# A change to a kernel

A Trainium2 kernel in Tile. Each change is traced through the code before it is run; then its result is given, and at the end why.

## The inputs

From the reference program:

~~~python
kernel_name = 'mk_gnn_preln_d1_gnn_r8_ca77dd'
_drawn_inputs = setup_inputs
def setup_inputs(seed: int=0):
    np.random.seed(seed)
    _w = jnp.asarray
    def _rec_inputs():
        import jax
        import jax.numpy as jnp
        _gk = jax.random.key(seed)
        x = -0.000202 + 1 * jax.random.normal(jax.random.fold_in(_gk, 1), (6250, 128), jnp.float32)
        src = jax.random.randint(jax.random.fold_in(_gk, 2), (200000,), 0, 6250, jnp.int32)
        dst = jnp.minimum((6250 * jax.random.uniform(jax.random.fold_in(_gk, 3), (200000,)) ** 2.0).astype(jnp.int32), 49999)
        _o = jnp.argsort(dst, stable=True)
        src = src[_o]
        dst = dst[_o]
        edge_attr_20 = jax.random.uniform(jax.random.fold_in(_gk, 11), (200000, 20), jnp.float32, 0.0, 1)
        edge_weight1 = jax.random.uniform(jax.random.fold_in(_gk, 13), (200000, 1), jnp.float32, 0.0, 1)
        return (x, src, dst, edge_attr_20, edge_weight1)
    x, src, dst, edge_attr_20, edge_weight1 = _rec_inputs()
    def _L0_gnn_setup():
        import jax, jax.numpy as jnp
        import numpy as np
        N_ATOMS = 6250
        N_PAIRS = 200000
        F = 128
        NF = 128
        RBF = 20
        LOG2 = float(np.log(2.0))
        def shifted_softplus(x):
            return jax.nn.softplus(x) - LOG2
        key = jax.random.key(seed)
        ks = jax.random.split(key, 12)
        inv = lambda n: 1.0 / np.sqrt(n)
        return {'atomic_embedding': jax.random.normal(ks[0], (N_ATOMS, F), jnp.float32), 'pair_indices': jax.random.randint(ks[1], (2, N_PAIRS), 0, N_ATOMS, jnp.int32), 'f_ij': jax.random.uniform(ks[2], (N_PAIRS, RBF), jnp.float32), 'f_ij_cutoff': jax.random.uniform(ks[3], (N_PAIRS, 1), jnp.float32), 'W_in': jax.random.normal(ks[4], (F, NF), jnp.float32) * inv(F), 'W_f1': jax.random.normal(ks[5], (RBF, NF), jnp.float32) * inv(RBF), 'b_f1': jnp.zeros((NF,), jnp.float32), 'W_f2': jax.random.normal(ks[6], (NF, NF), jnp.float32) * inv(NF), 'b_f2': jnp.zeros((NF,), jnp.float32), 'W_o1': jax.random.normal(ks[7], (NF, F), jnp.float32) * inv(NF), 'b_o1': jnp.zeros((F,), jnp.float32), 'W_o2': jax.random.normal(ks[8], (F, F), jnp.float32) * inv(F), 'b_o2': jnp.zeros((F,), jnp.float32)}
    _L0_gnn_all = _L0_gnn_setup()
    _L0_gnn_in = {k: v for k, v in _L0_gnn_all.items() if k in ('W_in', 'W_f1', 'b_f1', 'W_f2', 'b_f2', 'W_o1', 'b_o1', 'W_o2', 'b_o2')}
    del _L0_gnn_all
    return {'x': x, 'src': src, 'dst': dst, 'edge_attr_20': edge_attr_20, 'edge_weight1': edge_weight1, 'L0_gnn_W_in': _L0_gnn_in['W_in'], 'L0_gnn_W_f1': _L0_gnn_in['W_f1'], 'L0_gnn_b_f1': _L0_gnn_in['b_f1'], 'L0_gnn_W_f2': _L0_gnn_in['W_f2'], 'L0_gnn_b_f2': _L0_gnn_in['b_f2'], 'L0_gnn_W_o1': _L0_gnn_in['W_o1'], 'L0_gnn_b_o1': _L0_gnn_in['b_o1'], 'L0_gnn_W_o2': _L0_gnn_in['W_o2'], 'L0_gnn_b_o2': _L0_gnn_in['b_o2']}
def setup_inputs(seed=0):
    import zlib
    import numpy as np
    out = dict(_drawn_inputs(seed))
    spreads = {'L0_gnn_b_f1': (0.0, 0.1),
     'L0_gnn_b_f2': (0.0, 0.1),
     'L0_gnn_b_o1': (0.0, 0.1),
     'L0_gnn_b_o2': (0.0, 0.1)}
    factors = {}
    for name, (base, spread) in spreads.items():
        noise = np.random.default_rng([zlib.crc32(name.encode()), seed]).standard_normal(out[name].shape)
        drawn = base * np.exp(spread * noise) if base else spread * noise
        out[name] = jnp.asarray(drawn.astype(out[name].dtype))
    for name, factor in factors.items():
        out[name] = (out[name] * factor).astype(out[name].dtype)
    return out
~~~

## The kernel

This version passes the check below.

~~~python
from contextlib import ExitStack
import concourse.bass as bass
import concourse.tile as tile
from concourse import mybir
from concourse._compat import with_exitstack
F32 = mybir.dt.float32
BF16 = mybir.dt.bfloat16
I32 = mybir.dt.int32
I16 = mybir.dt.int16
F16 = mybir.dt.float16
AF = mybir.ActivationFunctionType
ALU = mybir.AluOpType
AX = mybir.AxisListType
PSUM = bass.MemoryType.PSUM
DRAM = bass.MemoryType.DRAM
SP = mybir.EngineType.SP
EPS = 1e-5
P = 128
SC = 1024
SEG = 512
SLOW = (2, 2, 2, 2)
FAST = (3, 3, 2)
HALF_RATE = (2, 2)
FIRST = ([1, 3], [5, 7])
PREP_GAP = 9
TAIL_AHEAD = 5
FLAG_AT = 40
WIN = 42
NR = 3 * WIN
NACC = 4
EARLY_N = 256
@with_exitstack
def tile_gnn(ctx: ExitStack, tc: tile.TileContext, x, fB, cT, srcT, srcr, dstr, win_, wf1, wf2, bias, bo1c, wo1,
             wo2, consts, ident, out, n_edges):
    nc = tc.nc
    N = out.shape[0]
    NP = x.shape[0]
    NB, RB, BE = fB.shape
    EP = NB * BE
    KF = 6 * RB
    K1 = KF + 3
    FE = RB * BE // P
    NSC = EP // SC
    HALF = NSC // 2
    NCH = -(-n_edges // P)
    NQ = -(-NCH // 4)
    NPT = NP // P
    groups = node_groups(NP)
    tgroups = [(g * 512, min(4, (NP - g * 512) // P)) for g in range(-(-NP // 512))]
    NG = len(groups)
    caps = base_caps(NP, NSC)
    ACC_R = NP + P
    ZR = 10 if ACC_R % 10 == 0 else 1
    K1_END, K2_END, K3_END = 2, 8, 140
    Z2, Z3 = [0,0,1,1,2,2,3,3,4,4], [12+3*j for j in range(10)]
    CE = min(128, EP // P)
    spread = big(NSC)
    rounds, dense_units = dense_plan(NQ, NP, prep_start(NG)) if spread else ([], {})
    dense_slot = {q: (k, j) for k, qs in enumerate(rounds) for j, q in enumerate(qs)}
    order = {}
    for q in range(NQ):
        if q not in dense_slot:
            for c in range(min(4, NCH - 4 * q)):
                order[4 * q + c] = len(order)
    RET = max(120, len(order) - 64)
    cp = ctx.enter_context(tc.tile_pool(name="cp", bufs=1))
    dp = ctx.enter_context(tc.tile_pool(name="dp", bufs=1, space=DRAM))
    edge = ctx.enter_context(ExitStack())
    ld = edge.enter_context(tc.tile_pool(name="ld", bufs=3))
    wk = edge.enter_context(tc.tile_pool(name="wk", bufs=2))
    sp_ = edge.enter_context(tc.tile_pool(name="sp", bufs=4))
    ps = edge.enter_context(tc.tile_pool(name="ps", bufs=2, space=PSUM))
    accs = []
    for k in range(NACC):
        a_ = dp.tile([ACC_R, P], F32, name=f"acc{k}")
        accs.append(a_)
    tab = dp.tile([NP * 3, P], BF16, name="tab")
    reld = dp.tile([NSC, SC], BF16, name="reld")
    src16 = dp.tile([NSC, SC], I16, name="src16")
    fsd = dp.tile([NB, 6, RB * BE], BF16, name="fsd")
    con = cp.tile([P, 16], F32, name="con")
    loads = {}
    st = {}
    fst = {}
    idt = cp.tile([P, P], F32, name="idt")
    x_sb = cp.tile([P, NPT, P], F32, name="x_sb")
    win_sb = cp.tile([P, P], F32, name="win_sb")
    w1f = cp.tile([K1, P], F32, name="w1f")
    w2 = cp.tile([P, P], F32, name="w2")
    bf = cp.tile([3, P], F32, name="bf")
    bo2b = cp.tile([P, P], F32, name="bo2b")
    bo1_sb = cp.tile([P, 1], F32, name="bo1_sb")
    nbo1 = cp.tile([P, 1], F32, name="nbo1")
    srcT_sb = cp.tile([P, EP // P], I32, name="srcT_sb")
    cT_sb = cp.tile([P, EP // P], F32, name="cT_sb")
    wo1_sb = cp.tile([P, P], F32, name="wo1_sb")
    wo2_sb = cp.tile([P, P], F32, name="wo2_sb")
    accT = cp.tile([P, NP], F32, name="accT")
    zero = accT[:, :ACC_R // ZR] if ZR > 1 else cp.tile([P, ACC_R], F32, name="zero")
    iot = cp.tile([P, 512], F16, name="iot")
    rowid = con[:, 0:1]
    wgt = con[:, 1:2]
    wgt2 = con[:, 2:3]
    trash = con[:, 3:4]
    half = con[:, 4:5]
    def zero_piece(eng, k, j, parts=1):
        v = accs[k].rearrange("(p t) f -> p (t f)", p=P).rearrange("p (r e) -> r p e", r=ZR)
        w = ACC_R // ZR // parts
        for h in range(parts):
            eng.dma_start(v[j][:, h * w:(h + 1) * w], zero[:, :w])
    def xt_load(g):
        o, T = groups[g]
        nc.sync.dma_start(x_sb[:, o // P:o // P + T], x[o:o + T * P, :].rearrange("(t p) f -> p t f", p=P))
    pst = {}
    def prep_stat(g):
        o, T = groups[g]
        bn = wk.tile([P, 4, 6], F32, tag="bn", name="bn", bufs=1)
        mv = wk.tile([P, 4, 2], F32, tag="mv", name="mv", bufs=1)
        for t in range(T):
            nc.vector.bn_stats(bn[:, t], x_sb[:, o // P + t])
        for t in range(T):
            nc.vector.bn_aggr(mv[:, t], bn[:, t])
        var = wk.tile([P, 4], F32, tag="var", name="var", bufs=1)
        nc.vector.tensor_scalar(var[:, :T], mv[:, :T, 1], EPS, None, op0=ALU.add)
        pst[g] = {"mv": mv, "var": var}
    def prep_rs0(g):
        T = groups[g][1]
        r0 = wk.tile([P, 4], F32, tag="r0", name="r0", bufs=1)
        nc.scalar.activation(r0[:, :T], pst[g]["var"][:, :T], AF.Ln)
        nc.scalar.activation(r0[:, :T], r0[:, :T], AF.Exp, scale=-0.5)
        pst[g]["r0"] = r0
    def prep_norm(g):
        o, T = groups[g]
        rs = wk.tile([P, 4], F32, tag="rs", name="rs", bufs=1)
        r0 = pst[g]["r0"]
        nc.vector.tensor_tensor(rs[:, :T], r0[:, :T], r0[:, :T], op=ALU.mult)
        nc.vector.tensor_tensor(rs[:, :T], rs[:, :T], pst[g]["var"][:, :T], op=ALU.mult)
        nc.vector.tensor_scalar(rs[:, :T], rs[:, :T], -0.5, 1.5, op0=ALU.mult, op1=ALU.add)
        nc.vector.tensor_tensor(rs[:, :T], rs[:, :T], r0[:, :T], op=ALU.mult)
        xn = wk.tile([P, 4, P], F32, tag="rm", name="xn", bufs=1)
        for t in range(T):
            nc.vector.tensor_scalar(xn[:, t], x_sb[:, o // P + t], pst[g]["mv"][:, t, 0:1], rs[:, t:t + 1],
                                    op0=ALU.subtract, op1=ALU.mult)
        pst[g]["xn"] = xn
    def prep_tp(g):
        T = groups[g][1]
        hps = ps.tile([P, 4, P], F32, tag="W", name="hps")
        for t in range(T):
            nc.tensor.transpose(hps[:, t, :], pst[g]["xn"][:, t, :], idt)
        pst[g]["hps"] = hps
    def prep_relu(g):
        T = groups[g][1]
        h = wk.tile([P, 4, P], F32, tag="h", name="h", bufs=1)
        nc.scalar.activation(h[:, :T], pst[g]["hps"][:, :T], AF.Relu)
        pst[g]["h"] = h
    def prep_mm(g):
        T = groups[g][1]
        xps = ps.tile([P, 4, P], F32, tag="W", name="xps")
        for t in range(T):
            nc.tensor.matmul(xps[:, t, :], pst[g]["h"][:, t, :], win_sb, start=True, stop=True)
        pst[g]["xs"] = xps
    def prep_x1(g):
        T = groups[g][1]
        x3 = wk.tile([P, 4, 3, P], BF16, tag="x3", name="x3", bufs=1)
        nc.scalar.copy(x3[:, :T, 0], pst[g]["xs"][:, :T])
        pst[g]["x3"] = x3
    def prep_rm(g):
        T = groups[g][1]
        rm = wk.tile([P, 4, P], F32, tag="rm", name="rm", bufs=1)
        nc.vector.tensor_tensor(rm[:, :T], pst[g]["xs"][:, :T], pst[g]["x3"][:, :T, 0], op=ALU.subtract)
        pst[g]["rm"] = rm
    def prep_x2(g):
        T = groups[g][1]
        nc.scalar.copy(pst[g]["x3"][:, :T, 1], pst[g]["rm"][:, :T])
    def prep_x3(g):
        o, T = groups[g]
        w = T * P
        x3 = pst[g]["x3"]
        nc.vector.tensor_tensor(x3[:, :T, 2], pst[g]["rm"][:, :T], x3[:, :T, 1], op=ALU.subtract)
        tab_write(g)
    def tab_write(g):
        o, T = groups[g]
        nc.sync.dma_start(tab[o * 3:(o + T * P) * 3, :].rearrange("(t p k) f -> p t k f", t=T, k=3),
                          pst[g]["x3"][:, :T])
        del pst[g]
    def fb_load(b):
        t_ = ld.tile([P, FE], F32, tag="fb", name="fb", bufs=2)
        nc.sync.dma_start(t_, fB[b].rearrange("r e -> (r e)").rearrange("(p e) -> p e", p=P))
        fst[b] = {"f": t_}
    def fb_1(b):
        f3 = wk.tile([P, 3, FE], BF16, tag="f3", name="f3", bufs=2)
        nc.scalar.copy(f3[:, 0], fst[b]["f"])
        fst[b]["f3"] = f3
    def fb_2(b):
        fr = wk.tile([P, FE], F32, tag="fr", name="fr", bufs=1)
        nc.vector.tensor_tensor(fr, fst[b]["f"], fst[b]["f3"][:, 0], op=ALU.subtract)
        fst[b]["fr"] = fr
    def fb_3(b):
        nc.scalar.copy(fst[b]["f3"][:, 1], fst[b]["fr"])
    def fb_4(b):
        f3 = fst[b]["f3"]
        nc.vector.tensor_tensor(f3[:, 2], fst[b]["fr"], f3[:, 1], op=ALU.subtract)
        v = fsd[b].rearrange("g (p e) -> p g e", p=P)
        nc.sync.dma_start(v[:, 0:3], f3[:, 0:1].to_broadcast([P, 3, FE]))
        nc.sync.dma_start(v[:, 3:5], f3[:, 1:2].to_broadcast([P, 2, FE]))
        nc.sync.dma_start(v[:, 5:6], f3[:, 2:3])
        del fst[b]
    def load_sc(s):
        n = min(SC, NQ * SEG - s * SC)
        pp, hh, nh = s % HALF, s // HALF, n // SEG
        top = caps[s]
        ft = fts[s % len(fts)]
        b, o = s * SC // BE, s * SC % BE
        nc.sync.dma_start(ft[:KF, :n], fsd[b].rearrange("g (r e) -> (g r) e", r=RB)[:, o:o + n])
        sb = ld.tile([P, SC], I16, tag="sb", name="sb")
        nc.sync.dma_start(sb[:, :n], src16[s:s + 1, :n].to_broadcast([P, n]))
        rb = ld.tile([NR, SC], BF16, tag="rb", name="rb")
        nc.sync.dma_start(rb[:, :n], reld[s:s + 1, :n].to_broadcast([NR, n]))
        wn = ld.tile([NR, 2, P], BF16, tag="wn", name="wn")
        _, regs = nc.values_load_multi_w_load_instructions(
            base_i[pp:pp + 1, hh, 0:nh], engines=[SP], min_val=0, max_val=top,
            skip_runtime_bounds_check_because="clamped on the chip to [0, top]")
        for j in range(nh):
            nc.sync.dma_start(wn[:, j, :], tab[bass.ds(regs[j] * 3, NR), :])
        loads[s] = (ft, sb, rb, wn)
    def s1_pe(q):
        ft = loads[q // 2][0]
        j = q % 2
        z = ps.tile([P, 512], F32, tag="z", name="z")
        nc.tensor.matmul(z, ws, ft[:K1, j * SEG:(j + 1) * SEG], start=True, stop=True)
        st[q] = {"z": z}
    def s1_exp(q):
        e = wk.tile([P, 512], F32, tag="e", name="e")
        nc.scalar.activation(e, st[q]["z"], AF.Abs)
        nc.scalar.activation(e, e, AF.Exp, scale=-1.0)
        st[q]["e"] = e
    def s1_ln(q):
        l = wk.tile([P, 512], F32, tag="l", name="l")
        nc.scalar.activation(l, st[q]["e"], AF.Ln, bias=half, scale=0.5)
        st[q]["l"] = l
    def s1_oh(q):
        rb = loads[q // 2][2]
        j = q % 2
        oh = wk.tile([NR, 512], BF16, tag="oh", name="oh")
        nc.vector.tensor_scalar(oh, rb[:, j * SEG:(j + 1) * SEG], rowid[:NR], None, op0=ALU.is_equal)
        st[q]["oh"] = oh
    def s1_eq(q):
        if q in dense_slot:
            return
        sb = loads[q // 2][1]
        j = q % 2
        eq = wk.tile([P, 4, P], F32, tag="eq", name="eq", bufs=3)
        nc.vector.tensor_tensor(eq, sb[:, j * SEG:(j + 1) * SEG].rearrange("p (c i) -> p c i", c=4),
                                srcT_sb[:, q * 4:q * 4 + 4].unsqueeze(2).to_broadcast([P, 4, P]), op=ALU.is_equal)
        st[q]["eq"] = eq
    def s1_guard(q):
        a = wk.tile([P, 512], F32, tag="a", name="a")
        nc.vector.scalar_tensor_tensor(a, st[q]["z"], 0.0, st[q]["l"], op0=ALU.max, op1=ALU.add)
        st[q]["a"] = a
    def nchunks(q):
        return min(4, NCH - 4 * q)
    def s2_pe_x(q):
        wn = loads[q // 2][3]
        j = q % 2
        xg = ps.tile([P, 4, P], F32, tag="xg", name="xg", bufs=1)
        for c in range(4):
            nc.tensor.matmul(xg[:, c, :], st[q]["oh"][:, c * P:(c + 1) * P], wn[:, j, :], start=True, stop=True)
        st[q]["xg"] = xg
    def s2_pe_w(q):
        W = ps.tile([P, 4, P], F32, tag="W", name="W")
        nc.tensor.matmul(W.rearrange("p c f -> p (c f)"), ones3[:, :P], b2rep.rearrange("k c f -> k (c f)"),
                         start=True, stop=False)
        for c in range(4):
            nc.tensor.matmul(W[:, c, :], st[q]["a"][:, c * P:(c + 1) * P], w2, start=False, stop=(c == 3))
        st[q]["W"] = W
    def s2_copy(q):
        xc = wk.tile([P, 4, P], F32, tag="xc", name="xc")
        for c in range(4):
            nc.scalar.mul(xc[:, c, :], st[q]["xg"][:, c, :], cT_sb[:, 4 * q + c:4 * q + c + 1])
        st[q]["xc"] = xc
    def s2_m(q):
        m = ms[q % 3]
        nc.vector.tensor_tensor(m[:, :, :P], st[q]["W"], st[q]["xc"], op=ALU.mult)
        st[q]["m"] = m
    def s3_pe(q):
        if q in dense_slot:
            return
        m = st[q]["m"]
        st[q]["p"] = []
        for h in range(2):
            pp = ps.tile([P, 2, 256], F32, tag="P", name="pp")
            for c in range(2):
                k = 2 * h + c
                nc.tensor.matmul(pp[:, c, :129], st[q]["eq"][:, k, :], m[:, k, :129], start=True, stop=True)
            st[q]["p"].append(pp)
    def s3_copy(q, h):
        if q in dense_slot:
            if h == 0:
                s4_part(q, 0)
            return
        if h == 0:
            st[q]["s"] = sp_.tile([P, 4, 132], F32, tag="s", name="s")
        nc.scalar.copy(st[q]["s"][:, 2 * h:2 * h + 2, :129], st[q]["p"][h][:, :, :129])
    def s3_idx(q):
        if q in dense_slot:
            s4_rem(q, 1)
            return
        s = st[q]["s"]
        jf = sp_.tile([P, 4], F32, tag="jf", name="jf")
        if late.get("jg") != q // 8:
            late["jg"] = q // 8
            late["jd"] = sp_.tile([P, 32], F32, tag="jd", name="jd", bufs=2)
            q8 = q // 8 * 32
            n8 = min(32, EP // P - q8)
            nc.vector.tensor_scalar(late["jd"][:, :n8], srcT_sb[:, q8:q8 + n8], trash, None, op0=ALU.subtract)
        jd = late["jd"][:, 4 * (q % 8):4 * (q % 8) + 4]
        ji = sp_.tile([P, 4], I32, tag="ji", name="ji")
        nc.vector.scalar_tensor_tensor(jf, s[:, :, 128], wgt2, jd, op0=ALU.is_lt, op1=ALU.mult)
        nc.vector.tensor_scalar(ji, jf, trash, None, op0=ALU.add)
        st[q]["ji"] = ji
    def acc_of(k):
        if k < K1_END:
            return 0
        if k < K2_END:
            return k % 2
        if k < K3_END:
            return k % 3
        if k < RET:
            return k % 4
        return 1 + k % 3
    def s4_part(q, k):
        r_, j = dense_slot[q]
        if j == 0 and k == 0:
            parts[r_] = wk.tile([P, 8, 3, P], BF16, tag="parts", name="parts")
            sfs[r_] = wk.tile([P, 8], F32, tag="sf", name="sf")
        src_ = st[q]["m"][:, :, :P] if k == 0 else st[q]["rem"]
        nc.scalar.copy(parts[r_][:, 4 * j:4 * j + 4, k], src_)
    def s4_rem(q, k):
        r_, j = dense_slot[q]
        pt = parts[r_][:, 4 * j:4 * j + 4]
        if k == 1:
            rem = wk.tile([P, 4, P], F32, tag="rem", name="rem", bufs=1)
            nc.vector.tensor_tensor(rem, st[q]["m"][:, :, :P], pt[:, :, 0], op=ALU.subtract)
            nc.vector.tensor_copy(sfs[r_][:, 4 * j:4 * j + 4], srcT_sb[:, 4 * q:4 * q + 4])
            st[q]["rem"] = rem
        else:
            nc.vector.tensor_tensor(pt[:, :, 2], st[q]["rem"], pt[:, :, 1], op=ALU.subtract)
            del st[q]
    def unit_oh(u):
        r_, b, d = u
        w = min(512, NP - b * 512)
        oh = wk.tile([P, 512], BF16, tag="doh", name="doh", bufs=6)
        nc.vector.tensor_scalar(oh[:, :w], iot[:, :w], float(512 * b), sfs[r_][:, d:d + 1], op0=ALU.add,
                                op1=ALU.is_equal)
        dst_[u] = oh
    def unit_mm(u):
        r_, b, d = u
        w = min(512, NP - b * 512)
        if d == 0:
            dst_["dn"] = ps.tile([P, 512], F32, tag="dn", name="dn", bufs=1)
        oh = dst_.pop(u)
        for k in range(3):
            nc.tensor.matmul(dst_["dn"][:, :w], parts[r_][:, d, k], oh[:, :w], start=(d == 0 and k == 0),
                             stop=(d == 4 * len(rounds[r_]) - 1 and k == 2))
    def unit_evac(r_, b):
        w = min(512, NP - b * 512)
        v = accT[:, b * 512:b * 512 + w]
        if r_ == 0:
            nc.vector.tensor_copy(v, dst_.pop("dn")[:, :w])
        else:
            nc.vector.tensor_tensor(v, dst_.pop("dn")[:, :w], v, op=ALU.add)
    parts, sfs, dst_ = {}, {}, {}
    def s3_scatter(q):
        if q in dense_slot:
            return
        for c in range(nchunks(q)):
            nc.gpsimd.indirect_dma_start(
                out=accs[acc_of(order[4 * q + c])][:, :],
                out_offset=bass.IndirectOffsetOnAxis(ap=st[q]["ji"][:, c:c + 1], axis=0), in_=st[q]["s"][:, c, :P],
                in_offset=None, compute_op=ALU.add)
        del st[q]
    idx = {}
    late = {}
    def load_idx(s):
        dst_sb = wk.tile([HALF, SC], I32, tag="idx", name="dst_sb", bufs=2)
        nc.sync.dma_start(dst_sb, dstr[s * HALF:(s + 1) * HALF])
        src_i = wk.tile([HALF, SC], I32, tag="idx", name="src_i", bufs=2)
        nc.sync.dma_start(src_i, srcr[s * HALF:(s + 1) * HALF])
        idx[s] = (dst_sb, src_i)
    def src_cast(s, eng):
        s16 = wk.tile([HALF, SC], I16, tag="s16", name="s16", bufs=1)
        eng.tensor_copy(s16, idx[s][1])
        nc.sync.dma_start(src16[s * HALF:(s + 1) * HALF, :], s16)
    with tc.manual_schedule():
        nc.scalar.preload_act_table_set("natural_log_exp_and_others")
        nc.gpsimd.memset(zero, 0.0)
        for j in range(ZR * 4 // 10):
            zero_piece(nc.gpsimd, 0, j)
        fts = []
        for i in range(3):
            ft_ = cp.tile([P, SC], BF16, name=f"ft{i}")
            fts.append(ft_)
            nc.gpsimd.memset(ft_[96:P, :], 1.0)
        nc.gpsimd.iota(iot, pattern=[[1, 512]], base=0, channel_multiplier=0, allow_small_or_imprecise_dtypes=True)
        xt_load(0)
        nc.scalar.dma_start(con, consts)
        fb_load(0)
        nc.scalar.dma_start(idt, ident)
        load_idx(0)
        nc.sync.dma_start(win_sb, win_)
        nc.sync.dma_start(w1f, wf1)
        nc.sync.dma_start(srcT_sb[:, :CE], srcT[:, :CE])
        nc.sync.dma_start(w2, wf2)
        nc.sync.dma_start(bf, bias[0:1, :].to_broadcast([3, P]))
        nc.sync.dma_start(cT_sb[:, :CE], cT[:, :CE])
        base_i = cp.tile([HALF, 2, 2], I32, name="base_i")
        ext = cp.tile([HALF, 4], F32, name="ext")
        onesc = cp.tile([P, 1], F32, name="onesc")
        ones3 = cp.tile([3, 512], BF16, name="ones3")
        nc.vector.memset(onesc, 1.0)
        def split3(dst, src, rows, c0, tag):
            p = cp.tile([rows, 3, P], BF16, name=f"{tag}_parts")
            r = cp.tile([rows, P], F32, name=f"{tag}_rem")
            nc.vector.tensor_copy(p[:, 0], src)
            nc.vector.tensor_tensor(r, src, p[:, 0], op=ALU.subtract)
            nc.vector.tensor_copy(p[:, 1], r)
            nc.vector.tensor_tensor(p[:, 2], r, p[:, 1], op=ALU.subtract)
            nc.vector.tensor_scalar(dst, p[:, 0], con[:rows, c0:c0 + 1], None, op0=ALU.mult)
            for k in range(1, 3):
                nc.vector.scalar_tensor_tensor(dst, p[:, k], con[:rows, c0 + k:c0 + k + 1], dst, op0=ALU.mult,
                                               op1=ALU.add)
        def rel(s):
            dst_sb = idx[s][0]
            nc.vector.tensor_scalar(base_i[:, s, :], dst_sb[:, ::SEG], con[:HALF, 5 + s:6 + s], 0.0, op0=ALU.min,
                                    op1=ALU.max)
            rel_f = wk.tile([HALF, SC], F32, tag="rel_f", name="rel_f", bufs=1)
            nc.vector.tensor_tensor(
                rel_f.rearrange("p (h e) -> p h e", h=2), dst_sb.rearrange("p (h e) -> p h e", h=2),
                base_i[:, s, :].unsqueeze(2).to_broadcast([HALF, 2, SEG]), op=ALU.subtract)
            rel_b = wk.tile([HALF, SC], BF16, tag="rel_b", name="rel_b", bufs=1)
            nc.vector.tensor_scalar(rel_b, rel_f, 255.0, None, op0=ALU.min)
            nc.sync.dma_start(reld[s * HALF:(s + 1) * HALF, :], rel_b)
            return rel_f
        def rel_ext(s, rel_f):
            nc.vector.tensor_reduce(ext[:, s:s + 1], rel_f, axis=AX.X, op=ALU.max)
            nc.vector.tensor_reduce(ext[:, 2 + s:3 + s], rel_f, axis=AX.X, op=ALU.min)
        prep_stat(0)
        prep_rs0(0)
        fb_1(0)
        prep_norm(0)
        prep_tp(0)
        fb_2(0)
        prep_relu(0)
        prep_mm(0)
        fb_3(0)
        fb_4(0)
        rel0 = rel(0)
        prep_x1(0)
        prep_rm(0)
        prep_x2(0)
        prep_x3(0)
        src_cast(0, nc.gpsimd)
        ws = cp.tile([K1, P], BF16, name="ws")
        split3(ws, w1f, K1, 7, "w1")
        load_sc(0)
        nc.vector.memset(ones3, 1.0)
        b2p = cp.tile([3, P], BF16, name="b2p")
        split3(b2p, bf, 3, 10, "b2")
        b2rep = cp.tile([3, 4, P], BF16, name="b2rep")
        nc.gpsimd.tensor_copy(b2rep, b2p.unsqueeze(1).to_broadcast([3, 4, P]))
        for j in range(ZR * 4 // 10, ZR):
            zero_piece(nc.gpsimd, 0, j)
        ms = []
        for i in range(3):
            m_ = cp.tile([P, 4, 132], F32, name=f"m{i}")
            nc.vector.tensor_copy(m_[:, :, 128:129], wgt.unsqueeze(1).to_broadcast([P, 4, 1]))
            ms.append(m_)
        if NQ > 2:
            load_sc(1)
        if NB > 1:
            fb_load(1)
        for j in range(ZR):
            zero_piece(nc.sync, 1, j)
        hooks = {}
        def at(i, point, fn, *a):
            hooks.setdefault((i, point), []).append((fn, a))
        def run(i, point):
            for fn, a in hooks.pop((i, point), []):
                fn(*a)
        def late_cols():
            nc.sync.dma_start(srcT_sb[:, CE:], srcT[:, CE:])
            nc.sync.dma_start(cT_sb[:, CE:], cT[:, CE:])
        if spread:
            at(3, "D2", rel_ext, 0, rel0)
        else:
            rel_ext(0, rel0)
        if CE < EP // P:
            at(20, "L", late_cols)
        def second_half():
            r = rel(1)
            src_cast(1, nc.vector)
            rel_ext(1, r)
        if spread:
            at(12, "L", load_idx, 1)
            at(14, "D2", second_half)
        else:
            load_idx(1)
            second_half()
        for j in range(ZR):
            at(Z2[j] if spread else 0, "L", zero_piece, nc.sync, 2, j)
        for j in range(ZR):
            at(Z3[j] if spread else 0, "L", zero_piece, nc.sync, 3, j)
        for g in range(1, NG):
            if not spread:
                xt_load(g)
                for fn in (prep_stat, prep_rs0, prep_norm, prep_tp, prep_relu, prep_mm, prep_x1, prep_rm, prep_x2,
                           prep_x3):
                    fn(g)
                continue
            t0 = prep_start(g)
            at(t0 - 3, "L", xt_load, g)
            at(t0 - 1, "D2", prep_stat, g)
            at(t0, "A1", prep_rs0, g)
            at(t0, "D2", prep_norm, g)
            at(t0 + 1, "PE2", prep_tp, g)
            at(t0 + 2, "A1", prep_relu, g)
            at(t0 + 2, "PE2", prep_mm, g)
            at(t0 + 3, "A1", prep_x1, g)
            at(t0 + 3, "D1", prep_rm, g)
            at(t0 + 3, "A2", prep_x2, g)
            at(t0 + 3, "D2", prep_x3, g)
        for b in range(1, NB):
            t0 = 2 if b == 1 else 8 * b - 8
            if b > 1:
                at(max(0, t0 - 3), "L", fb_load, b)
            at(t0, "A1", fb_1, b)
            at(t0, "D2", fb_2, b)
            at(t0 + 1, "A1", fb_3, b)
            at(t0 + 1, "D2", fb_4, b)
        mid = NQ // 2 if spread else 0
        def late_loads():
            nc.sync.dma_start(bo2b, bias[1:2, :].to_broadcast([P, P]))
            nc.sync.dma_start(bo1_sb, bo1c)
            nc.sync.dma_start(wo1_sb, wo1)
            nc.sync.dma_start(wo2_sb, wo2)
        def late_bias():
            nc.vector.tensor_scalar(nbo1, bo1_sb, -1.0, None, op0=ALU.mult)
            bb = wk.tile([P, 4, P], F32, tag="rm", name="bb", bufs=1)
            nc.vector.tensor_copy(bb[:, 0], bo1_sb.to_broadcast([P, P]))
            bps = ps.tile([P, 4, P], F32, tag="W", name="bps")
            nc.tensor.matmul(bps[:, 0], bb[:, 0], wo2_sb, start=True, stop=True)
            nc.vector.tensor_tensor(bo2b, bo2b, bps[:, 0], op=ALU.add)
        def r0_load(g):
            o, T = tgroups[g]
            t_ = ld.tile([P, 4, P], F32, tag="f3", name="r0t", bufs=2)
            nc.sync.dma_start(t_[:, :T], accs[0][o:o + T * P, :].rearrange("(t p) f -> p t f", p=P))
            pst["r", g] = t_
        def r0_tp(g):
            T = tgroups[g][1]
            tp = ps.tile([P, 4, P], F32, tag="dn", name="rtp", bufs=1)
            for t in range(T):
                nc.tensor.transpose(tp[:, t, :], pst["r", g][:, t, :], idt)
            pst["p", g] = tp
        def r0_add(g):
            o, T = tgroups[g]
            v = accT[:, o:o + T * P]
            u = pst["p", g].rearrange("p t f -> p (t f)")[:, :T * P]
            if rounds:
                nc.vector.tensor_tensor(v, u, v, op=ALU.add)
            else:
                nc.vector.tensor_copy(v, u)
        def x_bias(t):
            n = min(4, NPT - t)
            v = x_sb[:, t:t + n]
            nc.vector.tensor_tensor(v, v, bo2b.unsqueeze(1).to_broadcast([P, n, P]),
                                    op=ALU.add)
        at(mid, "L", late_loads)
        at(mid + 2 if spread else 0, "D2", late_bias)
        for t in range(0, NPT, 4):
            i = mid + 8 * (t // 4) if spread else 0
            at(min(i + 4, NQ + 1), "D2", x_bias, t)
        for g in range(len(tgroups)):
            i = NQ - (len(order) - RET) // 4 + 3 + g if spread else NQ + 2
            at(min(i, NQ + 2), "L", r0_load, g)
            at(min(i + 2, NQ + 3), "PE2", r0_tp, g)
            at(min(i + 3, NQ + 4), "D1", r0_add, g)
        for q in dense_slot:
            at(q + 3, "A1", s4_part, q, 1)
            at(q + 3, "D1", s4_rem, q, 2)
        for i, us in dense_units.items():
            for u in us:
                at(i - 1, "D1", unit_oh, u)
                at(i, "PE2", unit_mm, u)
                if u[2] == 4 * len(rounds[u[0]]) - 1:
                    at(i + 1, "D0", unit_evac, u[0], u[1])
        flagf = cp.tile([HALF, 4], F32, name="flagf")
        flag1 = cp.tile([1, 1], F32, name="flag1")
        flagi = cp.tile([1, 1], I32, name="flagi")
        def flag_pe():
            nc.vector.tensor_scalar(flagf[:, 0:2], ext[:, 0:2], float(WIN), None, op0=ALU.is_ge)
            nc.vector.tensor_scalar(flagf[:, 2:4], ext[:, 2:4], 0.0, None, op0=ALU.is_lt)
            late["fps"] = ps.tile([P, 4], F32, tag="W", name="fps")
            nc.tensor.matmul(late["fps"][:1, :], onesc[:HALF], flagf, start=True, stop=True)
        def flag_dve():
            nc.vector.tensor_reduce(flag1, late["fps"][:1, :], axis=AX.X, op=ALU.max)
            nc.vector.tensor_scalar(flagi, flag1, 0.0, float(NCH), op0=ALU.is_gt, op1=ALU.mult)
        at(FLAG_AT if spread else NQ + 3, "PE2", flag_pe)
        at(FLAG_AT + 1 if spread else NQ + 4, "D1", flag_dve)
        cut = NQ - 8 if spread else NQ + 5
        def iteration(i):
            if i % 2 == 0 and i // 2 + 2 <= (NQ - 1) // 2:
                load_sc(i // 2 + 2)
            run(i, "L")
            run(i, "D0")
            if i < NQ:
                s1_pe(i)
                s1_exp(i)
                s1_ln(i)
                s1_oh(i)
                s1_eq(i)
            run(i, "A1")
            run(i, "D1")
            if 0 <= i - 1 < NQ:
                s2_pe_x(i - 1)
                s2_pe_w(i - 1)
                s2_copy(i - 1)
            if i < NQ:
                s1_guard(i)
            if 0 <= i - 1 < NQ:
                s2_m(i - 1)
            if 0 <= i - 2 < NQ:
                s3_pe(i - 2)
                s3_copy(i - 2, 0)
                s3_copy(i - 2, 1)
            run(i, "PE2")
            run(i, "A2")
            if 0 <= i - 2 < NQ:
                s3_idx(i - 2)
            run(i, "D2")
            if 0 <= i - 2 < NQ:
                s3_scatter(i - 2)
        for i in range(cut):
            iteration(i)
    trips = nc.values_load(flagi, min_val=0, max_val=NCH, skip_runtime_bounds_check_because="0 or the number of chunks")
    with tc.For_i(0, trips, 1) as ci:
        dcol = wk.tile([P, 1], I32, bufs=1, tag="dcol", name="dcol")
        nc.sync.dma_start(dcol, dstr.rearrange("s (e o) -> (s e) o", o=1)[bass.ds(ci * P, P), :])
        rcol = wk.tile([P, 1], BF16, bufs=1, tag="rcol", name="rcol")
        nc.sync.dma_start(rcol, reld.rearrange("s (e o) -> (s e) o", o=1)[bass.ds(ci * P, P), :])
        scol = wk.tile([P, 1], I32, bufs=1, tag="scol", name="scol")
        nc.sync.dma_start(scol, srcr.rearrange("s (e o) -> (s e) o", o=1)[bass.ds(ci * P, P), :])
        ccol = wk.tile([P, 1], F32, bufs=1, tag="ccol", name="ccol")
        nc.sync.dma_start(ccol, cT[:, bass.ds(ci, 1)])
        sb = wk.tile([P, P], I32, bufs=1, tag="fsb", name="fsb")
        nc.sync.dma_start(sb, srcr.rearrange("s e -> (s e)")[bass.ds(ci * P, P)].unsqueeze(0).to_broadcast([P, P]))
        ft = wk.tile([P, P], BF16, bufs=1, tag="fft", name="fft")
        nc.vector.memset(ft[96:P, :], 1.0)
        fsel = fsd.rearrange("b g (r e) -> b (g r) e", r=RB)
        nc.sync.dma_start(ft[:KF, :], fsel[bass.ds(ci // (BE // P), 1), :, bass.ds((ci % (BE // P)) * P, P)]
                          .rearrange("o m e -> (o m) e"))
        x3 = wk.tile([P, 3, P], BF16, bufs=1, tag="fx3", name="fx3")
        nc.gpsimd.indirect_dma_start(out=x3.rearrange("p k f -> p (k f)"), out_offset=None,
                                     in_=tab.rearrange("(n k) f -> n (k f)", k=3),
                                     in_offset=bass.IndirectOffsetOnAxis(ap=dcol[:, 0:1], axis=0))
        ok = wk.tile([P, 4], F32, bufs=1, tag="ok", name="ok")
        nc.vector.tensor_scalar(ok[:, 0:1], rcol, float(WIN), None, op0=ALU.is_ge)
        nc.vector.tensor_scalar(ok[:, 1:2], rcol, 0.0, None, op0=ALU.is_lt)
        nc.vector.tensor_tensor(ok[:, 2:3], ok[:, 0:1], ok[:, 1:2], op=ALU.add)
        nc.vector.tensor_tensor(ok[:, 3:4], ok[:, 2:3], ccol, op=ALU.mult)
        xw = wk.tile([P, P], F32, bufs=1, tag="fxw", name="fxw")
        nc.vector.tensor_tensor(xw, x3[:, 0], x3[:, 1], op=ALU.add)
        nc.vector.tensor_tensor(xw, xw, x3[:, 2], op=ALU.add)
        z = ps.tile([P, P], F32, tag="z", name="fz")
        nc.tensor.matmul(z, ws, ft[:K1, :], start=True, stop=True)
        e = wk.tile([P, P], F32, bufs=1, tag="fe", name="fe")
        nc.scalar.activation(e, z, AF.Abs)
        nc.scalar.activation(e, e, AF.Exp, scale=-1.0)
        nc.scalar.activation(e, e, AF.Ln, bias=half, scale=0.5)
        a = wk.tile([P, P], F32, bufs=1, tag="fa", name="fa")
        nc.vector.scalar_tensor_tensor(a, z, 0.0, e, op0=ALU.max, op1=ALU.add)
        W = ps.tile([P, P], F32, tag="W", name="fW")
        nc.tensor.matmul(W, ones3[:, :P], b2rep[:, 0, :], start=True, stop=False)
        nc.tensor.matmul(W, a, w2, start=False, stop=True)
        m = wk.tile([P, 132], F32, bufs=1, tag="fm", name="fm")
        nc.vector.tensor_copy(m[:, 128:129], wgt)
        nc.vector.scalar_tensor_tensor(m[:, :P], W, ok[:, 3:4], xw, op0=ALU.mult, op1=ALU.mult)
        eq = wk.tile([P, P], F32, bufs=1, tag="feq", name="feq")
        nc.vector.tensor_tensor(eq, sb, scol.to_broadcast([P, P]), op=ALU.is_equal)
        pp = ps.tile([P, 132], F32, tag="P", name="fpp")
        nc.tensor.matmul(pp[:, :129], eq, m[:, :129], start=True, stop=True)
        s = wk.tile([P, P], F32, bufs=1, tag="fs", name="fs")
        nc.scalar.copy(s, pp[:, :P])
        dlt = wk.tile([P, 2], F32, bufs=1, tag="dlt", name="dlt")
        nc.vector.tensor_scalar(dlt[:, 0:1], scol, trash, None, op0=ALU.subtract)
        nc.vector.scalar_tensor_tensor(dlt[:, 1:2], pp[:, 128:129], wgt2, dlt[:, 0:1], op0=ALU.is_lt, op1=ALU.mult)
        ji = wk.tile([P, 1], I32, bufs=1, tag="fji", name="fji")
        nc.vector.tensor_scalar(ji, dlt[:, 1:2], trash, None, op0=ALU.add)
        nc.gpsimd.indirect_dma_start(out=accs[1][:, :], out_offset=bass.IndirectOffsetOnAxis(ap=ji[:, 0:1], axis=0),
                                     in_=s, in_offset=None, compute_op=ALU.add)
    with tc.manual_schedule():
        for i in range(cut, NQ + 5):
            iteration(i)
        assert not hooks, hooks.keys()
    edge.close()
    la = ctx.enter_context(tc.tile_pool(name="la", bufs=TAIL_AHEAD + 2))
    tk = ctx.enter_context(tc.tile_pool(name="tk", bufs=3))
    pt = ctx.enter_context(tc.tile_pool(name="pt", bufs=2, space=PSUM))
    with tc.manual_schedule():
        tl = {}
        TG = len(tgroups)
        def t_load(g, k):
            o, T = tgroups[g]
            t_ = la.tile([P, 4, P], F32, tag=f"a{k}", name="ta_in")
            nc.sync.dma_start(t_[:, :T], accs[k][o:o + T * P, :].rearrange("(t p) f -> p t f", p=P))
            tl.setdefault(g, {})[k] = t_
        def t_sum1(g):
            T = tgroups[g][1]
            a2 = tl[g][2]
            nc.gpsimd.tensor_tensor(a2[:, :T], a2[:, :T], tl[g][3][:, :T], op=ALU.add)
        def t_sum2(g):
            T = tgroups[g][1]
            a1 = tl[g][1]
            eng = nc.vector if g % 2 else nc.gpsimd
            eng.tensor_tensor(a1[:, :T], a1[:, :T], tl[g][2][:, :T], op=ALU.add)
        def t_tp(g):
            tp = pt.tile([P, 4, P], F32, tag="tp", name="tp")
            for t in range(tgroups[g][1]):
                nc.tensor.transpose(tp[:, t, :], tl[g][1][:, t, :], idt)
            tl[g]["tp"] = tp
        def t_cp(g):
            o, w = tgroups[g][0], tgroups[g][1] * P
            oT = tk.tile([P, 512], F32, tag="oT", name="oT")
            nc.vector.tensor_tensor(oT[:, :w], tl[g]["tp"].rearrange("p t f -> p (t f)")[:, :w], accT[:, o:o + w],
                                    op=ALU.add)
            tl[g]["oT"] = oT
        def t_z(g):
            w = tgroups[g][1] * P
            z = pt.tile([P, 512], F32, tag="z", name="tz", bufs=4)
            nc.tensor.matmul(z[:, :w], wo1_sb, tl[g]["oT"][:, :w], start=True, stop=True)
            tl[g]["z"] = z
        def t_ln(g):
            w = tgroups[g][1] * P
            z = tl[g]["z"]
            e = tk.tile([P, 512], F32, tag="e", name="te")
            nc.scalar.activation(e[:, :w], z[:, :w], AF.Abs, bias=bo1_sb)
            nc.scalar.activation(e[:, :w], e[:, :w], AF.Exp, scale=-1.0)
            l = tk.tile([P, 512], F32, tag="l", name="tl")
            nc.scalar.activation(l[:, :w], e[:, :w], AF.Ln, bias=half, scale=0.5)
            tl[g]["l"] = l
        def t_act(g):
            w = tgroups[g][1] * P
            a = tk.tile([P, 512], F32, tag="a", name="ta")
            nc.vector.scalar_tensor_tensor(a[:, :w], tl[g]["z"][:, :w], nbo1, tl[g]["l"][:, :w], op0=ALU.max,
                                           op1=ALU.add)
            tl[g]["act"] = a
        def t_y(g):
            y = pt.tile([P, 4, P], F32, tag="y", name="ty")
            for t in range(tgroups[g][1]):
                nc.tensor.matmul(y[:, t, :], tl[g]["act"][:, t * P:(t + 1) * P], wo2_sb, start=True, stop=True)
            tl[g]["y"] = y
        def t_out(g):
            o, T = tgroups[g]
            w = T * P
            y = tk.tile([P, 4, P], F32, tag="yo", name="yo")
            nc.vector.tensor_tensor(y[:, :T], tl[g]["y"][:, :T], x_sb[:, o // P:o // P + T, :], op=ALU.add)
            full = min(T, max(0, (N - o) // P))
            if full:
                nc.sync.dma_start(out[o:o + full * P, :].rearrange("(t p) f -> p t f", p=P), y[:, :full])
            rest = min(N - o, w) - full * P
            if rest > 0:
                nc.sync.dma_start(out[o + full * P:o + full * P + rest, :], y[:rest, full, :])
            del tl[g]
        ends = [1 + (len(order) + j) % 3 for j in range(3)]
        for g in range(0, min(TAIL_AHEAD, TG), 2):
            for k in ends:
                for h in range(g, min(g + 2, TAIL_AHEAD, TG)):
                    t_load(h, k)
        for j in range(-1, TG + 4):
            if TAIL_AHEAD <= j + TAIL_AHEAD < TG:
                for k in (1, 2, 3):
                    t_load(j + TAIL_AHEAD, k)
            if j + 1 < TG:
                t_sum1(j + 1)
                t_sum2(j + 1)
            if 0 <= j < TG:
                t_tp(j)
            if 0 <= j - 1 < TG:
                t_cp(j - 1)
                t_z(j - 1)
            if 0 <= j - 3 < TG:
                t_act(j - 3)
                t_y(j - 3)
            if 0 <= j - 1 < TG:
                t_ln(j - 1)
            if 0 <= j - 4 < TG:
                t_out(j - 4)
def dense_plan(nq, n, busy):
    nb = -(-n // 512)
    rounds, units = [], {}
    i, prev = 8, 0
    while True:
        for size in (2, 1):
            r, t, plan = len(rounds), i, []
            for b in range(nb):
                d = 0
                for k in (SLOW if t < busy or b % 2 else FAST) if size == 2 else HALF_RATE:
                    plan += [(t, (r, (b + 2) % nb, d + j)) for j in range(k)]
                    d += k
                    t += 1
            if t <= nq - 13:
                break
        else:
            return rounds, units
        rounds.append((FIRST[r] if r < 2 else [prev + 8, prev + 24])[:size])
        for j, u in plan:
            units.setdefault(j, []).append(u)
        prev, i = i, t
def node_groups(n):
    first = min(EARLY_N, n)
    return [(0, first // P)] + [(o, min(2, (n - o) // P)) for o in range(first, n, 256)]
def big(n_sc):
    return n_sc >= 64
def prep_start(g):
    return 6 + PREP_GAP * (g - 1)
def base_caps(n, n_sc):
    groups = node_groups(n)
    caps = []
    for s in range(n_sc):
        ready = n
        if big(n_sc) or s < 2:
            for g in range(1, len(groups)):
                if prep_start(g) + 3 >= 2 * s - 4:
                    ready = groups[g][0]
                    break
        caps.append(ready - WIN)
    return caps
def _layout(inputs):
    import numpy as np
    p = "L0_gnn_"
    x = np.asarray(inputs["x"])
    src, dst = np.asarray(inputs["src"]), np.asarray(inputs["dst"])
    f, c = np.asarray(inputs["edge_attr_20"]), np.asarray(inputs["edge_weight1"])
    n, e = x.shape[0], src.shape[0]
    rb = f.shape[1]
    be = 4 * SC
    np_ = -(-n // P) * P
    ep = -(-e // be) * be
    pad = ep - e
    xp = np.pad(x, ((0, np_ - n), (0, 0)))
    fp = np.pad(f, ((0, pad), (0, 0)))
    srcp = np.pad(src, (0, pad))
    dstp = np.pad(dst, (0, pad), mode="edge")
    n_sc = ep // SC
    caps = np.array(base_caps(np_, n_sc), np.float32)
    lane = np.arange(P)
    con = np.zeros((P, 16), np.float32)
    con[:, 0] = lane // 3
    con[:, 1] = np.power(3.0, 63.0 - lane)
    con[:, 2] = 2.0 * con[:, 1]
    con[:, 3] = np_ + lane
    con[:, 4] = 0.5
    con[:n_sc // 2, 5] = caps[:n_sc // 2]
    con[:n_sc // 2, 6] = caps[n_sc // 2:]
    part = np.array([0, 1, 2, 0, 1, 0])
    for r in range(6 * rb + 3):
        con[r, 7 + (part[r // rb] if r < 6 * rb else r - 6 * rb)] = 1.0
    for r in range(3):
        con[r, 10 + r] = 1.0
    idt = np.eye(P).astype(np.float32)
    wf1, bf1 = np.asarray(inputs[p + "W_f1"]), np.asarray(inputs[p + "b_f1"])
    return {
        "x": xp,
        "fB": fp.reshape(-1, be, rb).transpose(0, 2, 1),
        "cT": np.pad(c[:, 0], (0, pad)).reshape(-1, P).T,
        "srcT": srcp.reshape(-1, P).T,
        "srcr": srcp.reshape(-1, SC),
        "dstr": dstp.reshape(-1, SC),
        "win": np.asarray(inputs[p + "W_in"]),
        "wf1": np.concatenate([wf1] * 6 + [bf1[None]] * 3, 0),
        "wf2": np.asarray(inputs[p + "W_f2"]),
        "bias": np.stack([np.asarray(inputs[p + "b_f2"]), np.asarray(inputs[p + "b_o2"])]),
        "bo1": np.asarray(inputs[p + "b_o1"]).reshape(-1, 1),
        "wo1": np.asarray(inputs[p + "W_o1"]),
        "wo2": np.asarray(inputs[p + "W_o2"]),
        "consts": con,
        "ident": idt,
    }
def kernel(**inputs):
    import numpy as np
    import concourse.bacc as bacc
    from concourse.bass_utils import run_bass_kernel_spmd
    n_nodes, n_edges = inputs["x"].shape[0], inputs["src"].shape[0]
    nc = bacc.Bacc("TRN2", target_bir_lowering=False, num_devices=1)
    arrays, args = {}, []
    for name, a in _layout(inputs).items():
        a = np.ascontiguousarray(a)
        arrays[f"in_{name}_dram"] = a
        args.append(nc.dram_tensor(f"in_{name}_dram", a.shape, mybir.dt.from_np(a.dtype), kind="ExternalInput").ap())
    args.append(nc.dram_tensor("out_0_dram", (n_nodes, P), F32, kind="ExternalOutput").ap())
    with tile.TileContext(nc) as tc:
        tile_gnn(tc, *args, n_edges)
    r = run_bass_kernel_spmd(nc, [arrays], core_ids=[0])
    return r.results[0]["out_0_dram"]
~~~

## The check

Each version is built for the chip and then run in the instruction-level simulator with its race detector on. The run must end, and the outputs must be finite and agree with the reference within bounds. A version can fail by a data race, a semaphore race, a deadlock, NaN or inf, wrong values, a read of memory that it has not written, or a refusal by the build. The simulator fills memory that was never written with NaN and refuses most reads of bytes that still belong to an earlier tile. Tile gives a tile its slot at its first write; tiles of one tag take their slots in the order in which the code first writes them, while other ready work may be reordered; a deadlock over slots is found when the kernel is built.

## Change 1, to the kernel above

~~~diff
--- before.py
+++ after.py
@@ -20,7 +20,8 @@
 SEG = 512
 SLOW = (2, 2, 2, 2)
 FAST = (3, 3, 2)
-HALF_RATE = (2, 2)
+LAST = (8,)
+EARLY = 0
 FIRST = ([1, 3], [5, 7])
 PREP_GAP = 9
 TAIL_AHEAD = 5
@@ -557,7 +558,7 @@
             pst["r", g] = t_
         def r0_tp(g):
             T = tgroups[g][1]
-            tp = ps.tile([P, 4, P], F32, tag="dn", name="rtp", bufs=1)
+            tp = ps.tile([P, 4, P], F32, tag="W", name="rtp")
             for t in range(T):
                 nc.tensor.transpose(tp[:, t, :], pst["r", g][:, t, :], idt)
             pst["p", g] = tp
@@ -606,7 +607,6 @@
             nc.vector.tensor_scalar(flagi, flag1, 0.0, float(NCH), op0=ALU.is_gt, op1=ALU.mult)
         at(FLAG_AT if spread else NQ + 3, "PE2", flag_pe)
         at(FLAG_AT + 1 if spread else NQ + 4, "D1", flag_dve)
-        cut = NQ - 8 if spread else NQ + 5
         def iteration(i):
             if i % 2 == 0 and i // 2 + 2 <= (NQ - 1) // 2:
                 load_sc(i // 2 + 2)
@@ -639,8 +639,9 @@
             run(i, "D2")
             if 0 <= i - 2 < NQ:
                 s3_scatter(i - 2)
-        for i in range(cut):
+        for i in range(NQ + 5):
             iteration(i)
+        assert not hooks, hooks.keys()
     trips = nc.values_load(flagi, min_val=0, max_val=NCH, skip_runtime_bounds_check_because="0 or the number of chunks")
     with tc.For_i(0, trips, 1) as ci:
         dcol = wk.tile([P, 1], I32, bufs=1, tag="dcol", name="dcol")
@@ -697,10 +698,6 @@
         nc.vector.tensor_scalar(ji, dlt[:, 1:2], trash, None, op0=ALU.add)
         nc.gpsimd.indirect_dma_start(out=accs[1][:, :], out_offset=bass.IndirectOffsetOnAxis(ap=ji[:, 0:1], axis=0),
                                      in_=s, in_offset=None, compute_op=ALU.add)
-    with tc.manual_schedule():
-        for i in range(cut, NQ + 5):
-            iteration(i)
-        assert not hooks, hooks.keys()
     edge.close()
     la = ctx.enter_context(tc.tile_pool(name="la", bufs=TAIL_AHEAD + 2))
     tk = ctx.enter_context(tc.tile_pool(name="tk", bufs=3))
@@ -770,11 +767,9 @@
             if rest > 0:
                 nc.sync.dma_start(out[o + full * P:o + full * P + rest, :], y[:rest, full, :])
             del tl[g]
-        ends = [1 + (len(order) + j) % 3 for j in range(3)]
-        for g in range(0, min(TAIL_AHEAD, TG), 2):
-            for k in ends:
-                for h in range(g, min(g + 2, TAIL_AHEAD, TG)):
-                    t_load(h, k)
+        for g in range(min(TAIL_AHEAD, TG)):
+            for k in (1, 2, 3):
+                t_load(g, k)
         for j in range(-1, TG + 4):
             if TAIL_AHEAD <= j + TAIL_AHEAD < TG:
                 for k in (1, 2, 3):
@@ -803,18 +798,30 @@
             r, t, plan = len(rounds), i, []
             for b in range(nb):
                 d = 0
-                for k in (SLOW if t < busy or b % 2 else FAST) if size == 2 else HALF_RATE:
+                for k in dense_rate(t, b, busy, nq, 4 * size):
                     plan += [(t, (r, (b + 2) % nb, d + j)) for j in range(k)]
                     d += k
                     t += 1
-            if t <= nq - 13:
+            if t <= nq + 3:
                 break
         else:
             return rounds, units
-        rounds.append((FIRST[r] if r < 2 else [prev + 8, prev + 24])[:size])
+        rounds.append((FIRST[r] if r < 2 else [prev + 6, prev + 6 + (i - prev) // 2])[:size])
         for j, u in plan:
             units.setdefault(j, []).append(u)
         prev, i = i, t
+def dense_rate(t, b, busy, nq, total):
+    if t >= nq - 1:
+        pat = LAST
+    elif t < EARLY or (t >= busy and b % 2 == 0):
+        pat = FAST
+    else:
+        pat = SLOW
+    out = []
+    while total > 0:
+        out.append(min(total, pat[len(out) % len(pat)]))
+        total -= out[-1]
+    return out
 def node_groups(n):
     first = min(EARLY_N, n)
     return [(0, first // P)] + [(o, min(2, (n - o) // P)) for o in range(first, n, 256)]
~~~

### Trace

1. Hunks in order.
   - Constants: `HALF_RATE` goes; `LAST = (8,)` and `EARLY = 0` come.
   - `r0_tp`: its PSUM tile moves from tag `dn` (bufs=1) to tag `W` (bufs=2).
   - `cut` goes. All `NQ + 5` iterations run in the first manual block, the assert moves there, and the `For_i` fallback follows them.
   - The tail loads accs 1, 2, 3 in plain order for the first groups (tag `a{k}`).
   - `dense_plan`: new rate function, new limit `t <= nq + 3`, new choice of dense quads. This touches `parts`, `sf`, `doh`, `dn` and `accT`.

2. Numbers. NP = 6272, EP = 49·4096 = 200704, NSC = 196, NCH = 1563, NQ = 391. `groups` has 25 entries, so busy = prep_start(25) = 6 + 9·24 = 222. nb = 13.

3. Plan by hand. While t < 222 each block takes SLOW, 4 iterations, so a round takes 52: rounds start at 8, 60, 112, 164, 216. Round 4 ends at 262. After that even blocks take 3 and odd blocks 4, 45 per round: 262→307→352. Round 7 starts at 352; block b=10 covers 387..389. At t=390, `if t >= nq - 1` selects LAST: b=11 puts 8 units in t=390 and b=12 puts 8 in t=391. It ends at 392 ≤ 394, so it is accepted. A further round of either size would need 13 steps to 405, so the plan ends with 8 rounds.

4. Are the new quads ready before use? Round 2 takes [66, 92]; round 5 [222, 245]; round 7 [313, 335]. Quad 335 finishes its third part at iteration 338 (`at(q + 3, "D1", s4_rem, q, 2)`), and round 7's first `unit_oh` is at 351. For round 2, parts are first written at iteration 68, while round 0, the previous owner of that slot of two, had its last unit at 59. No quad repeats. This place is sound.

5. Accumulation into `accT`. Round 0 copies and later rounds add. The last evacuations are at iterations 391 and 392, inside `range(395)`. `len(order)` = 1563 − 64 = 1499 and RET = 1435, so `r0_load` runs at 378+g, `r0_tp` at 380+g and `r0_add` at 381+g, the last at 393. Index 1435 belongs to quad 374, scattered at 376. Adds from `r0_add` and `unit_evac` commute and overlap only through tracked tiles.

6. Tag `W` with the transposes. In iteration i, W(i−1) and then rtp are written. In i+1, `r0_add` in D1 reads rtp, and W(i) takes the slot freed by `s2_m(i-1)`. The next rtp takes the freed rtp slot. Banks: z 2, xg 1, W 2, P 2, dn 1 = 8, unchanged; [P,4,P] fp32 is one 2 KiB bank. Moving off `dn` is needed, since `dn` is now held by dense units through 391.

7. Does `dn` (bufs=1) circulate? The t=390 block's first matmul needs the evacuation of the block ending at 389, at 390 "D0", ahead of PE2. The t=391 block likewise follows the 391 "D0" evacuation. Closed.

8. Slots of `doh`: `wk.tile([P, 512], BF16, tag="doh", name="doh", bufs=6)`. The writes come from `at(i - 1, "D1", unit_oh, u)` and the reads from `at(i, "PE2", unit_mm, u)`. So the D1 of iteration i−1 writes tiles for step i while those of step i−1 are still unread until PE2. At FAST the peak is 3 + 3 = 6, exactly the bufs. At t=390 the D1 of iteration 389 must write 8 tiles, with those of t=389 still outstanding.

9. Can the PE free enough? For t=389's tiles: on the PE, iteration 389 runs s1_pe(389), s2_pe_x(388), s2_pe_w(388), s3_pe(387), then PE2. These need oh(388), a(388) and m(387), all written by VectorE in iteration 388. So t=389's slots come free and six tiles of t=390 can be written. The seventh needs the slot of the first t=390 tile, whose reader is `unit_mm` in iteration 390's PE2.

10. What stands before that matmul on the PE? Iteration 390 first runs s1_pe(390), s2_pe_x(389) and `s2_pe_w(389)`. The last reads `st[q]["a"]` with q=389, written by `s1_guard(389)`. In `iteration`, `run(i, "D1")` stands before `if i < NQ: s1_guard(i)`, so guard(389) is queued on VectorE behind the seventh and eighth `unit_oh`. VectorE is strict FIFO, as the Trainium skill's TensorE page states, and MATMULs run in program order.

11. The cycle: seventh doh write → release by unit_mm(t=390, d=0) → behind s2_pe_w(389) on the PE → needs a(389) → behind the seventh doh write on VectorE. With code order kept per engine, as `tc.manual_schedule()` suggests, nothing breaks it. Could the builder lift guard(389) ahead as other ready work? That would take `a(389)` out of the cycle: guard has its z and l. The printed lines do not define how far a manual schedule reorders; its name and the hand-placed hook points speak for fixed order.

12. The next iteration repeats it: D1 of 390 wants 8 tiles for t=391, and guard(390) stands behind them while s2_pe_w(390) precedes PE2 of 391. Here too 8 exceeds 6.

13. Fallback after the iterations: it reads `flagi`, written at iteration 41, plus `reld`, `fsd` and `tab`, all long written, and adds into `accs[1]`, which the tail loads afterwards. The pools are still open until `edge.close()`. The assert holds: the latest hooks are `r0_add` at 393 and evacuation at 392. Tail loads: tags a1..a3 have 7 slots each, with 5 groups ahead plus 1 per step; the removed `ends` altered order only.

14. Weighing: data paths, the plan and the banks come out right. The one fault is the eight-unit burst against six `doh` slots, with the guard behind it. If order within VectorE is kept, it is certain, and the build finds it before any run. The only escape is reordering in the manual block. The forecast is a deadlock over `doh` slots.

Verdict before the run: it deadlocks (chance of passing: 36 in 100).

### Result

The version deadlocked.

~~~text
DeadlockException: Deadlock detected!
Tile doh_29691 (needed by I-29692, InstTensorScalarPtr from kernel.py::354) is waiting for a slot of tag 'doh' (without tag= or offset=, a tile's tag is its name) of pool 'wk' (bufs=6); all of that tag's slots are held by doh_29679, doh_29681, doh_29683, doh_29685, doh_29687, doh_29689.
Tile W_29786 (needed by I-29787, InstMatmult from kernel.py::272) is waiting for a slot of tag 'W' (without tag= or offset=, a tile's tag is its name) of pool 'ps' (bufs=2); all of that tag's slots are held by W_29700, rtp_29723.
Tile r0t_29750 (needed by I-29751, InstDMACopy from kernel.py::557) is waiting for a slot of tag 'f3' of pool 'ld' (bufs=2); all of that tag's slots are held by r0t_29589, r0t_29665.
If the tiles on a line above must be live at the same time, raise bufs= for their tag or give some of them another tag.
  line 907, in kernel: with tile.TileContext(nc) as tc:
~~~

## Trying a fix

Steps 8 to 11 found it: doh_29691 is the seventh t=390 tile, and doh_29679 to doh_29689 are the first six. The W_29786 and r0t_29750 lines follow from the blocked guard(389) and PE2. Eight slots hold one burst, keeping `LAST = (8,)`.

~~~diff
--- before.py
+++ after.py
@@ -351,5 +351,5 @@
         r_, b, d = u
         w = min(512, NP - b * 512)
-        oh = wk.tile([P, 512], BF16, tag="doh", name="doh", bufs=6)
+        oh = wk.tile([P, 512], BF16, tag="doh", name="doh", bufs=8)
         nc.vector.tensor_scalar(oh[:, :w], iot[:, :w], float(512 * b), sfs[r_][:, d:d + 1], op0=ALU.add,
                                 op1=ALU.is_equal)
~~~

With eight slots the t=390 burst waits only for the two readers of t=389, which need nothing queued after it on VectorE. The t=391 burst waits for t=390's readers, whose a(389) is already written and whose `r0_add` precedes the burst in D1. Two more slots cost 2 KiB per partition; a hand total near 203,000 bytes stays below 208 KiB. A space error or a fault in the moved fallback remains the risk, and looks small. Chance of passing: 88 in 100.

The patched version passed the check.

The pass confirms that eight `doh` slots remove the deadlock and that the larger `wk` fits; the patched version was not run on a chip. The patch cures the fault at the price of two more slots, and takes back no part of the change. `LAST = (6,)` is another place by count: the last round would end at 394, still within `nq + 3`; not run. The W line turns directly on `s2_m(388)`, queued on VectorE behind `guard(389)`, if W_29700 is, as likely, W(388).

## Why change 1 failed

The rule comes from the code and the message: one D1 burst may not need more `doh` slots than the tag has when the readers that free them stand on the PE behind work that waits for VectorE work queued after the burst. Before the change, SLOW and FAST wrote at most three tiles a step, so a burst and the one before it fitted six slots together, and `if t <= nq - 13:` ended the plan earlier.

On a chip. The build stops while the instructions are being ordered, so no program exists and nothing reaches a chip.

The trace in hindsight. Steps 8 to 11 decided it and hold. One number is false: step 5 writes `range(395)`, but `range(NQ + 5)` with NQ 391 is `range(396)`; the hooks named there fit in either, so the forecast did not depend on it. The trace closed the loop through `a(389)`; the message shows the neighbouring edge, the W slot. Both run through the same place in VectorE's order. Step 11 left open whether the manual block could be reordered; the result settles that the work behind the burst was not lifted far enough to break the loop. Step 12's second burst, at t=391, was not reached in the failing build. The patched version keeps both bursts of eight, and its pass shows that with eight slots both go through.

To carry over. When a change raises how many tiles of one tag a hook writes before their readers run, compare the single burst with `bufs`, then check whether the reader's engine first waits on work queued behind that burst.
